# A change to a kernel

A Trainium2 kernel in raw Bass. Each change is traced through the code before it is run; then its result is given, and at the end why.

## The inputs

The reference program's inputs, by name, type and shape:

~~~text
x: float32 [1, 128, 256]
ctx_1024: float32 [1, 12544, 256]
L0_attn_w_attn: float32 [256, 768]
L0_attn_b_attn: float32 [768]
L0_attn_w_proj: float32 [256, 256]
L0_attn_b_proj: float32 [256]
L0_ffn_W: float32 [256, 256]
L0_ffn_b: float32 [256]
L0_ffn_V_r: float32 [256, 32]
L0_ffn_C: float32 [256, 32]
~~~

## The kernel

This version passes the check below. Lines that stand in the diff are not repeated here, as marked.

~~~python
from contextlib import ExitStack
import concourse.bass as bass
from concourse import mybir
F32 = mybir.dt.float32
F32R = mybir.dt.float32r
BF16 = mybir.dt.bfloat16
ALU = mybir.AluOpType
ACT = mybir.ActivationFunctionType
AX_X = mybir.AxisListType.X
P = 128
NHEAD = 16
EPS = 1e-5
MASKED = -1e30
STEP = 4
SLOTS = 8
RING = STEP * SLOTS
LAG = 3
SPLITS = 5
PROBS = 4
ENDING = 2
def perceiver_kernel(nc, x, ctx_rows, ctx_cols, w_qk, b_qk, w_v, b_v, w_proj, b_proj,
                     w_ffn, b_ffn, v_r, c_t, out):
    T, D = x.shape
    DC = D // P
    TILES = ctx_rows.shape[1] // D
    STEPS = -(-TILES // STEP)
    HD = D // NHEAD
    GROUPS = 4
# ... lines 29 to 36 stand in the diff
        return min(STEP, TILES - s * STEP)
    with ExitStack() as ctx:
        def sb(name, shape, dt=F32):
            return ctx.enter_context(nc.sbuf_tensor(name, shape, dt))
        def psum(name, shape):
            return ctx.enter_context(nc.psum_tensor(name, shape, F32))
        def sem(name):
# ... lines 44 to 50 stand in the diff
        normed = sb("normed", [P, D])
        normed_t = sb("normed_t", [P, DC, P])
        query_t = sb("query_t", [P, DC, P])
        bn = sb("bn", [P, 9])
        mean_var = sb("mean_var", [P, 2])
        minus_half = sb("minus_half", [P, 1])
        rstd = sb("rstd", [P, 1])
        rows_ring = sb("rows_ring", [P, RING, D])
        cols_ring = sb("cols_ring", [P, RING, DC, P])
        neg_max = sb("neg_max", [P, 2, STEP])
        sums = sb("sums", [P, 2, STEP])
        inv_sums = sb("inv_sums", [P, 2, STEP])
        probs = sb("probs", [P, PROBS, 2, STEP, P], F32R)
        rows_split = sb("rows_split", [P, SPLITS, STEP, 2, D], F32R)
        ident = sb("ident", [P, P])
        ident_bf = sb("ident_bf", [P, P], BF16)
# ... lines 67 to 72 stand in the diff
        bqk_sb = sb("bqk_sb", [P, 2 * DC])
        wv_sb = sb("wv_sb", [P, DC, D])
        bv_sb = sb("bv_sb", [1, D])
        wproj_sb = sb("wproj_sb", [P, DC, D])
# ... lines 77 to 110 stand in the diff
        stats_ready = sem("stats_ready")
        rstd_ready = sem("rstd_ready")
        normed_ready = sem("normed_ready")
        turned = sem("turned")
        turn_copied = sem("turn_copied")
        turn_copied_first = sem("turn_copied_first")
        scores_ready = sem("scores_ready")
        max_ready = sem("max_ready")
        exps_ready = sem("exps_ready")
        inverted = sem("inverted")
        probs_high = sem("probs_high")
        probs_ready = sem("probs_ready")
        rows_high = sem("rows_high")
        rows_ready = sem("rows_ready")
        summed = sem("summed")
        x1_ready = sem("x1_ready")
        x1_bias_ready = sem("x1_bias_ready")
        x2_ready = sem("x2_ready")
        x2_bias_ready = sem("x2_bias_ready")
        q_ready = sem("q_ready")
        k_ready = sem("k_ready")
        v_ready = sem("v_ready")
        q_copied = sem("q_copied")
        k_copied = sem("k_copied")
        parity_ready = sem("parity_ready")
        v_copied = sem("v_copied")
        head_scores_ready = sem("head_scores_ready")
        head_max_ready = sem("head_max_ready")
        shifted_ready = sem("shifted_ready")
        head_exp_ready = sem("head_exp_ready")
# ... lines 141 to 161 stand in the diff
            sp.dma_start(x0[:], x).then_inc(x_landed, 16)
            def load_cols(s):
                slot, n = s % SLOTS, tiles_of(s)
                if s >= SLOTS:
                    sp.wait_ge(scores_ready, s - SLOTS + 1)
                sp.dma_start(cols_ring[:, slot * STEP:slot * STEP + n].rearrange("p t c e -> p (t c e)"),
                             ctx_cols[:, s * STEP * D:(s * STEP + n) * D]).then_inc(cols_landed[slot], 16)
            def load_rows(s):
                slot, n = s % SLOTS, tiles_of(s)
                if s >= SLOTS:
                    sp.wait_ge(rows_ready, s - SLOTS + 1)
                sp.dma_start(rows_ring[:, slot * STEP:slot * STEP + n].rearrange("p t d -> p (t d)"),
                             ctx_rows[:, s * STEP * D:(s * STEP + n) * D]).then_inc(rows_landed[slot], 16)
            load_cols(0)
            load_cols(1)
            load_rows(0)
            for s in range(2, STEPS):
                load_cols(s)
                load_rows(s - 1)
            load_rows(STEPS - 1)
            for dst, src in weights:
                sp.dma_start(dst[:], src).then_inc(weights_landed, 16)
            sp.wait_ge(x3_ready, 1)
            sp.dma_start(out, x3[:]).then_inc(out_stored, 16)
            sp.wait_ge(out_stored, 16)
        @block.gpsimd
        def _(pool):
            pool.memset(ident[:], 0.0).then_inc(pool_step, 1)
            pool.memset(ident_bf[:], 0.0).then_inc(pool_step, 1)
            pool.memset(mask[:], 0.0).then_inc(pool_step, 1)
# ... lines 192 to 198 stand in the diff
            pool.affine_select(out=ident_bf[:], in_=ident_bf[:], compare_op=ALU.not_equal, fill=1.0, base=0,
                               pattern=[[-1, P]], channel_multiplier=1).then_inc(consts_ready, 1)
            pool.affine_select(out=mask[:], in_=mask[:], compare_op=ALU.is_ge, fill=MASKED, base=0,
                               pattern=[[-1, P]], channel_multiplier=1).then_inc(consts_ready, 1)
            pool.affine_select(out=in_head[:], in_=in_head[:], compare_op=ALU.is_ge, fill=0.0, base=0,
                               pattern=[[-HD, P // HD]], channel_multiplier=1).then_inc(pool_step, 1)
            pool.wait_ge(pool_step, 5)
            pool.affine_select(out=in_head[:], in_=in_head[:], compare_op=ALU.is_ge, fill=0.0, base=HD - 1,
                               pattern=[[HD, P // HD]], channel_multiplier=-1).then_inc(consts_ready, 1)
            pool.wait_ge(consts_ready, NCONSTS)
            def inverse_std(n):
# ... lines 210 to 225 stand in the diff
                for c in range(DC):
                    pe.wait_ge(normed_ready, DC * n + c + 1)
                    pe.transpose(turn[c][:, 0:P], normed[:, c * P:(c + 1) * P], ident[:]).then_inc(turned, 1)
            def score(s):
                n, slot = tiles_of(s), s % SLOTS
                into = scores[s % len(scores)]
                pe.wait_ge(cols_landed[slot], 16 * (s // SLOTS + 1))
                if s >= len(scores):
                    pe.wait_ge(probs_ready, s - len(scores) + 1)
                for t in range(n):
                    for c in range(DC):
                        last = pe.matmul(into[:, t * P:(t + 1) * P], cols_ring[:, slot * STEP + t, c, :],
                                         query_t[:, c, :], start=(c == 0), stop=(c == DC - 1))
                last.then_inc(scores_ready, 1)
            def weigh(s):
                n, b, pb = tiles_of(s), s % SPLITS, s % PROBS
                pe.wait_ge(rows_ready, s + 1)
                pe.wait_ge(probs_ready, s + 1)
                for t in range(n):
                    if s < STEPS - ENDING:
                        pe.matmul(weighted[:], probs[:, pb, 0, t, :],
                                  rows_split[:, b, t].rearrange("p i d -> p (i d)"),
                                  start=(s == 0 and t == 0), stop=False, skip_group_check=True)
                        last = pe.matmul(weighted[:, 0:D], probs[:, pb, 1, t, :], rows_split[:, b, t, 0, :],
                                         start=False, stop=(s == STEPS - ENDING - 1 and t == n - 1),
                                         skip_group_check=True)
                    else:
                        for i in range(2):
                            pe.matmul(weighted_end[:, 0:D], probs[:, pb, 0, t, :], rows_split[:, b, t, i, :],
                                      start=(s == STEPS - ENDING and t == 0 and i == 0), stop=False,
                                      skip_group_check=True)
                        last = pe.matmul(weighted_end[:, 0:D], probs[:, pb, 1, t, :], rows_split[:, b, t, 0, :],
                                         start=False, stop=(s == STEPS - 1 and t == n - 1), skip_group_check=True)
                last.then_inc(summed, 1)
            def keep_warm(count, into=turn[0][:]):
                for _ in range(count):
                    pe.matmul(into, warm[:, 0:P], warm[:, 0:into.shape[-1]], start=True, stop=True)
            def mask_scores(j):
                pe.matmul(head_scores[j][:], ident_bf[:], mask[:].unsqueeze(1).to_broadcast([P, HM, P]),
                          start=True, stop=False, skip_group_check=True)
            pe.wait_ge(warm_ready, 1)
            keep_warm(WARM_START)
            pe.wait_ge(consts_ready, NCONSTS)
            mask_scores(2)
            mask_scores(3)
            keep_warm(WARM_X)
            turn_normed(0)
            pe.wait_ge(turn_copied, 1)
            pe.wait_ge(turn_copied_first, 1)
            for s in range(STEPS + LAG):
                if s < STEPS:
                    score(s)
                if s >= LAG:
# ... lines 279 to 292 stand in the diff
                last.then_inc(q_ready if n < DC else k_ready, 1)
            def values(c):
# ... lines 295 to 353 stand in the diff
                act.wait_ge(turned, DC * n + 1)
                act.copy(dst[:, 0, :], turn[0][:, 0:P]).then_inc(turn_copied_first, 1)
            def split_rows(s):
                n, slot, b = tiles_of(s), s % SLOTS, s % SPLITS
                act.wait_ge(rows_landed[slot], 16 * (s // SLOTS + 1))
                if s >= SPLITS:
                    act.wait_ge(summed, s - SPLITS + 1)
                act.copy(rows_split[:, b, 0:n, 0, :], rows_ring[:, slot * STEP:slot * STEP + n, :])\
                   .then_inc(rows_high, 1)
            def exponents(s):
                n, b, on = tiles_of(s), s % 2, scores[s % len(scores)]
                act.wait_ge(max_ready, s + 1)
                if s >= 2:
                    act.wait_ge(inverted, s - 1)
                for t in range(n):
                    last = act.activation(on[:, t * P:(t + 1) * P], on[:, t * P:(t + 1) * P], ACT.Exp,
                                          bias=neg_max[:, b, t:t + 1], accum_out=sums[:, b, t:t + 1])
                last.then_inc(exps_ready, 1)
            copy_turn(0, query_t)
# ... lines 373 to 408 stand in the diff
            def link(ins):
# ... lines 410 to 429 stand in the diff
            dve.memset(warm[:], 0.0).then_inc(warm_ready, 1)
            dve.memset(bn[:, 6:8], 0.0).then_inc(eps_ready, 1)
# ... lines 432 to 438 stand in the diff
                dve.wait_ge(exps_ready, s + 1)
                dve.reciprocal(inv_sums[:, b, 0:n], sums[:, b, 0:n]).then_inc(inverted, 1)
            def maximum(s):
                n, b = tiles_of(s), s % 2
                dve.wait_ge(scores_ready, s + 1)
                if s >= 2:
                    dve.wait_ge(exps_ready, s - 1)
                dve.tensor_reduce(neg_max[:, b, 0:n],
                                  scores[s % len(scores)][:, 0:n * P].rearrange("p (t q) -> p t q", q=P),
                                  AX_X, ALU.max, negate=True).then_inc(max_ready, 1)
            def normalize(s):
                n, b, pb, on = tiles_of(s), s % 2, s % PROBS, scores[s % len(scores)]
                if s >= PROBS:
                    dve.wait_ge(summed, s - PROBS + 1)
                dve.wait_ge(inverted, s + 1)
                dve.tensor_tensor(probs[:, pb, 0, 0:n, :], on[:, 0:n * P].rearrange("p (t q) -> p t q", q=P),
                                  inv_sums[:, b, 0:n].unsqueeze(2).to_broadcast([P, n, P]),
                                  ALU.mult).then_inc(probs_high, 1)
                dve.wait_ge(probs_high, s + 1)
                for t in range(n):
                    last = dve.scalar_tensor_tensor(probs[:, pb, 1, t, :], on[:, t * P:(t + 1) * P],
                                                    inv_sums[:, b, t:t + 1], probs[:, pb, 0, t, :].bitcast(F32),
                                                    ALU.mult, ALU.subtract)
                last.then_inc(probs_ready, 1)
            for s in range(STEPS + 1):
                if s >= 1:
                    invert(s - 1)
                if s < STEPS:
                    maximum(s)
                if s >= 1:
                    normalize(s - 1)
            dve.wait_ge(consts_ready, NCONSTS)
            dve.tensor_reduce(parity[:], in_head[:].rearrange("p (h e) -> p e h", e=2), AX_X, ALU.add)\
               .then_inc(parity_ready, 1)
            dve.wait_ge(weights_landed, 16 * len(weights))
            dve.wait_ge(summed, STEPS - ENDING)
            link(dve.tensor_tensor(x0[:], weighted[:, D:2 * D], x0[:], ALU.add))
            link(dve.tensor_tensor(x0[:], weighted[:, 0:D], x0[:], ALU.add))
# ... lines 477 to 492 stand in the diff
                   .then_inc(exp_t_copied[j], 1)
# ... lines 494 to 527 stand in the diff
            dve.scalar_tensor_tensor(x3[:], ffn_ps[:, 0:D], rstd[:, 0:1], x2_bias[:], ALU.mult, ALU.add)\
               .then_inc(x3_ready, 1)
def kernel(**inputs):
    import numpy as np
    import concourse.bacc as bacc
    from concourse import mybir as mb
    from concourse.bass_utils import run_bass_kernel_spmd
    x = np.asarray(inputs["x"])[0]
    context = np.asarray(inputs["ctx_1024"])[0]
    w_attn = np.asarray(inputs["L0_attn_w_attn"])
    b_attn = np.asarray(inputs["L0_attn_b_attn"])
    D = x.shape[1]
# ... lines 540 to 545 stand in the diff
        "ctx_rows": tiles.transpose(1, 0, 2, 3).reshape(P, TILES * D),
# ... lines 547 to 559 stand in the diff
    nc = bacc.Bacc("TRN2", target_bir_lowering=False, num_devices=1)
    args = [nc.dram_tensor(name, a.shape, mb.dt.from_np(a.dtype), kind="ExternalInput").ap()
            for name, a in arrays.items()]
    out = nc.dram_tensor("out_dram", x.shape, mb.dt.from_np(x.dtype), kind="ExternalOutput").ap()
    perceiver_kernel(nc, *args, out)
    result = run_bass_kernel_spmd(nc, [arrays], core_ids=[0])
    return result.results[0]["out_dram"][None]
~~~

## The check

Each version is built for the chip and then run in the instruction-level simulator with its race detector on. The run must end, and the outputs must be finite and agree with the reference within bounds. A version can fail by a data race, a semaphore race, a deadlock, NaN or inf, wrong values, a read of memory that it has not written, or a refusal by the build. The simulator fills memory that was never written with NaN and refuses most reads of bytes that still belong to an earlier tile. The race detector takes semaphore waits and drains, with what follows from them, as order. Queue order serves between TensorE's matmuls and transposes, except in the row-tile case below; on another engine it does not order a compute instruction's write after an earlier compute instruction's read, whatever the distance. It also counts as data races, when nothing orders them, two engines on one PSUM bank and 32-partition quadrant, reads included; two matmuls from different row tiles of one tiling mode into one bank and quadrant; and two Pool instructions in which different Q7 cores both read or both write the same 16 partitions, the cores being counted from each operand's start partition. A wait on an engine's compute instruction covers its earlier compute instructions. Most reads of SBUF or PSUM bytes last written under another tensor's name are refused, padding included.

## Change 1, to the kernel above

~~~diff
--- before.py
+++ after.py
@@ -29,8 +29,7 @@
     HM = NHEAD // GROUPS
     def head_of(j, m):
         return (m // 2) * (NHEAD // DC) + 2 * j + m % 2
-    R = v_r.shape[-1]
-    HA = HD + 1
+    R = v_r.shape[0]
     SCALE = float(HD) ** -0.5
     assert T == P
     def tiles_of(s):
@@ -44,7 +43,6 @@
             return ctx.enter_context(nc.semaphore(name))
         x0 = sb("x0", [P, D])
         x1 = sb("x1", [P, D])
-        x2 = sb("x2", [P, D])
         x1_bias = sb("x1_bias", [P, D])
         x2_bias = sb("x2_bias", [P, D])
         x3 = sb("x3", [P, D])
@@ -67,6 +65,7 @@
         mask = sb("mask", [P, P], BF16)
         warm = sb("warm", [P, 512], BF16)
         ones = sb("ones", [1, P])
+        ones_pad = sb("ones_pad", [P, 2, 32])
         in_head = sb("in_head", [P, P // HD])
         parity = sb("parity", [P, 2])
         wqk_sb = sb("wqk_sb", [P, DC, 2 * DC, P])
@@ -77,34 +76,44 @@
         bproj_sb = sb("bproj_sb", [P, D])
         wffn_sb = sb("wffn_sb", [P, DC, D])
         bffn_sb = sb("bffn_sb", [P, D])
-        vr_sb = sb("vr_sb", [P, DC, R])
+        vr_sb = sb("vr_sb", [R, DC, P])
         ct_sb = sb("ct_sb", [R, D])
         q_t = sb("q_t", [P, DC, P])
         k_t = sb("k_t", [P, DC, 2, P])
-        v_ones = sb("v_ones", [P, NHEAD, HA])
+        bq_scaled = sb("bq_scaled", [P, DC])
+        v_pad = sb("v_pad", [P, DC, 2, HM, 32])
         head_max = sb("head_max", [P, GROUPS, HM])
         shifted = sb("shifted", [P, GROUPS, HM, P])
         head_exp = sb("head_exp", [P, GROUPS, HM, P])
         head_exp_t = sb("head_exp_t", [P, GROUPS, HM, P])
-        head_inv = sb("head_inv", [P, NHEAD])
-        y = sb("y", [P, NHEAD, HD])
+        inv_t = sb("inv_t", [P, DC, P])
         y_t = sb("y_t", [P, DC, P])
-        low_t = sb("low_t", [R, P])
+        proj_sums = sb("proj_sums", [P, DC])
+        proj_means = sb("proj_means", [P, DC])
+        wproj_centred = sb("wproj_centred", [P, DC, D])
+        x1_bias_sum = sb("x1_bias_sum", [P, 1])
+        x1_bias_mean = sb("x1_bias_mean", [P, 1])
+        x1_bias_centred = sb("x1_bias_centred", [P, D])
+        spent = sb("spent", [P, D])
+        x2_centred_t = sb("x2_centred_t", [P, DC, P])
         bank = [psum(f"bank{i}", [P, 512]) for i in range(8)]
         scores = [bank[0], bank[1], bank[6], bank[7], bank[5]]
         weighted, weighted_end = bank[2], bank[6]
         turn = [bank[5], bank[7]]
         head_scores = [bank[0], bank[1], bank[3], bank[4]]
-        q_ps, k_ps, v_ps = [bank[7], bank[1]], [bank[6], bank[5]], bank[2]
+        q_ps, k_ps, v_ps = [bank[6], bank[5]], [bank[5], bank[7]], bank[2]
+        low_rank_ps = bank[6]
         exp_t_ps = [bank[7], bank[6], bank[5], bank[0]]
-        y_ps = bank[2]
-        proj_ps, low_ps, ffn_ps = bank[3], bank[0], bank[4]
+        y_t_ps = [bank[2], bank[1]]
+        x2_ps, x2_t_ps, ffn_ps = bank[3], [bank[6], bank[7]], bank[4]
         x_landed = sem("x_landed")
         warm_ready = sem("warm_ready")
         rows_landed = [sem(f"rows_landed{i}") for i in range(SLOTS)]
         cols_landed = [sem(f"cols_landed{i}") for i in range(SLOTS)]
         weights_landed = sem("weights_landed")
         consts_ready = sem("consts_ready")
+        pads_ready = sem("pads_ready")
+        bq_scaled_ready = sem("bq_scaled_ready")
         pool_step = sem("pool_step")
         dve_step = sem("dve_step")
         eps_ready = sem("eps_ready")
@@ -141,21 +150,22 @@
         exp_turned = sem("exp_turned")
         exp_t_copied = [sem(f"exp_t_copied{j}") for j in range(GROUPS)]
         y_summed = sem("y_summed")
-        y_ready = sem("y_ready")
-        y_turned = sem("y_turned")
-        y_t_copied = sem("y_t_copied")
-        y_t_copied_first = sem("y_t_copied_first")
-        proj_ready = sem("proj_ready")
-        low_ready = sem("low_ready")
-        low_copied = sem("low_copied")
+        y_t_ready = sem("y_t_ready")
+        low_rank_ready = sem("low_rank_ready")
+        wffn_ready = sem("wffn_ready")
+        act_step = sem("act_step")
+        x1_bias_centred_ready = sem("x1_bias_centred_ready")
+        wproj_centred_ready = sem("wproj_centred_ready")
+        x2_t_ready = sem("x2_t_ready")
+        x2_t_copied = sem("x2_t_copied")
         ffn_ready = sem("ffn_ready")
         x3_ready = sem("x3_ready")
         out_stored = sem("out_stored")
         weights = [(wqk_sb, w_qk), (bqk_sb, b_qk), (wv_sb, w_v), (bv_sb, b_v),
                    (wproj_sb, w_proj), (bproj_sb, b_proj.to_broadcast([P, D])), (wffn_sb, w_ffn), (bffn_sb, b_ffn.to_broadcast([P, D])),
                    (vr_sb, v_r), (ct_sb, c_t)]
-        NCONSTS = 7
-        WARM_START, WARM_X, WARM_NORM1, WARM_HEADS, WARM_Y, WARM_NORM2 = 4, 2, 10, 2, 1, 4
+        NCONSTS = 6
+        WARM_START, WARM_X, WARM_NORM1, WARM_TURNS = 4, 2, 1, (2, 3, 0, 0)
         block = ctx.enter_context(nc.Block())
         @block.sync
         def _(sp):
@@ -192,7 +202,6 @@
             pool.memset(in_head[:], 1.0).then_inc(pool_step, 1)
             pool.memset(minus_half[:], -0.5).then_inc(consts_ready, 1)
             pool.memset(ones[:], 1.0).then_inc(consts_ready, 1)
-            pool.memset(v_ones[:], 1.0).then_inc(consts_ready, 1)
             pool.wait_ge(pool_step, 4)
             pool.affine_select(out=ident[:], in_=ident[:], compare_op=ALU.not_equal, fill=1.0, base=0,
                                pattern=[[-1, P]], channel_multiplier=1).then_inc(consts_ready, 1)
@@ -210,16 +219,20 @@
                 pool.wait_ge(stats_ready, n + 1)
                 pool.tensor_tensor(rstd[:], mean_var[:, 1:2], minus_half[:], ALU.pow).then_inc(rstd_ready, 1)
             inverse_std(0)
+            pool.memset(v_pad[:], 0.0).then_inc(pads_ready, 1)
+            pool.memset(ones_pad[:, 0, 0:HD], 1.0).then_inc(pads_ready, 1)
+            pool.memset(ones_pad[:, 0, HD:], 0.0).then_inc(pads_ready, 1)
+            pool.memset(ones_pad[:, 1, 0:HD], 0.0).then_inc(pads_ready, 1)
+            pool.memset(ones_pad[:, 1, HD:], 1.0).then_inc(pads_ready, 1)
             for s in range(STEPS):
                 n, slot, b = tiles_of(s), s % SLOTS, s % SPLITS
                 pool.wait_ge(rows_high, s + 1)
                 pool.tensor_tensor(rows_split[:, b, 0:n, 1, :], rows_ring[:, slot * STEP:slot * STEP + n, :],
                                    rows_split[:, b, 0:n, 0, :].bitcast(F32), ALU.subtract).then_inc(rows_ready, 1)
+            pool.wait_ge(weights_landed, 16 * len(weights))
+            pool.tensor_scalar(bq_scaled[:], bqk_sb[:, 0:DC], SCALE, None, ALU.mult).then_inc(bq_scaled_ready, 1)
             inverse_std(1)
             inverse_std(2)
-            pool.wait_ge(x2_ready, 1)
-            pool.wait_ge(weights_landed, 16 * len(weights))
-            pool.tensor_tensor(x2_bias[:], x2[:], bffn_sb[:], ALU.add).then_inc(x2_bias_ready, 1)
         @block.tensor
         def _(pe):
             def turn_normed(n):
@@ -279,14 +292,22 @@
                     weigh(s - LAG)
             pe.wait_ge(probs_ready, STEPS)
             mask_scores(0)
+            mask_scores(1)
             pe.wait_ge(weights_landed, 16 * len(weights))
             pe.wait_ge(x1_ready, 1)
+            for c in range(DC):
+                pe.matmul(low_rank_ps[:, c * D:(c + 1) * D], vr_sb[:, c, :], ct_sb[:], start=(c == 0),
+                          stop=(c == DC - 1), skip_group_check=True).then_inc(low_rank_ready, 1)
             pe.matmul(v_ps[:, 0:D], ones[:], bv_sb[:], start=True, stop=False, skip_group_check=True)
             keep_warm(WARM_NORM1)
             turn_normed(1)
             pe.wait_ge(turn_copied, 2)
             pe.wait_ge(turn_copied_first, 2)
             for n in [*range(DC, 2 * DC), *range(DC)]:
+                if n == 0:
+                    pe.wait_ge(wffn_ready, DC)
+                elif n == 1:
+                    pe.wait_ge(k_copied, 1)
                 ps = q_ps[n][:, 0:P] if n < DC else k_ps[n - DC][:, 0:P]
                 for c in range(DC):
                     last = pe.matmul(ps, wqk_sb[:, c, n, :], normed_t[:, c, :], start=(c == 0), stop=(c == DC - 1))
@@ -295,59 +316,68 @@
                 return pe.matmul(v_ps[:, 0:D], normed_t[:, c, :], wv_sb[:, c, :], start=False,
                                  stop=(c == DC - 1), skip_group_check=True)
             values(0)
-            pe.wait_ge(k_copied, 1)
-            pe.wait_ge(q_copied, 1)
+            pe.wait_ge(k_copied, DC)
+            pe.wait_ge(q_copied, DC)
             for j in range(GROUPS):
                 rows = slice(32 * j, 32 * j + 32)
                 for m in range(HM):
                     last = pe.matmul(head_scores[j][:, m * P:(m + 1) * P], q_t[rows, m // 2, :],
                                      k_t[rows, m // 2, m % 2, :], start=False, stop=True, skip_group_check=True)
                 last.then_inc(head_scores_ready, 1)
-                if j == 0:
-                    mask_scores(1)
-                elif j == 1:
+                if j == 1:
                     values(1).then_inc(v_ready, 1)
-            def weigh_values(j):
-                pe.wait_ge(exp_t_copied[j], 1)
-                for m in range(HM):
-                    h = head_of(j, m)
-                    last = pe.matmul(y_ps[:, h * HA:(h + 1) * HA], head_exp_t[:, j, m, :], v_ones[:, h, :],
-                                     start=True, stop=True, skip_group_check=True)
-                last.then_inc(y_summed, 1)
-            for j in range(GROUPS):
+            def turn_exps(j):
                 pe.wait_ge(head_exp_ready, j + 1)
                 for m in range(HM):
                     last = pe.transpose(exp_t_ps[j][:, m * P:(m + 1) * P], head_exp[:, j, m, :], ident[:])
                 last.then_inc(exp_turned, 1)
-                keep_warm(WARM_HEADS, y_ps[:, NHEAD * HA:])
-                if j >= 1:
-                    weigh_values(j - 1)
-                    if j < GROUPS - 1:
-                        keep_warm(WARM_HEADS, y_ps[:, NHEAD * HA:])
-            weigh_values(GROUPS - 1)
-            keep_warm(WARM_Y)
-            for c in range(DC):
-                pe.wait_ge(y_ready, c + 1)
-                pe.transpose(turn[c][:, 0:P], y[:].rearrange("p h d -> p (h d)")[:, c * P:(c + 1) * P], ident[:])\
-                  .then_inc(y_turned, 1)
-            pe.wait_ge(y_t_copied_first, 1)
-            pe.wait_ge(y_t_copied, 1)
-            for c in range(DC):
-                last = pe.matmul(proj_ps[:, 0:D], y_t[:, c, :], wproj_sb[:, c, :], start=(c == 0),
+            def weigh_values(j):
+                c, e = j // 2, j % 2
+                pe.wait_ge(exp_t_copied[j], 1)
+                for m in range(HM):
+                    pe.matmul(y_t_ps[c][32 * m:32 * m + 32, 0:P], v_pad[:, c, e, m, :], head_exp_t[:, j, m, :],
+                              start=(e == 0), stop=False, skip_group_check=True)
+                for m in range(HM):
+                    last = pe.matmul(y_t_ps[c][32 * m:32 * m + 32, P:2 * P], ones_pad[:, e, :],
+                                     head_exp_t[:, j, m, :], start=False, stop=(e == 1), skip_group_check=True)
+                last.then_inc(y_summed, 1)
+            turn_exps(0)
+            keep_warm(WARM_TURNS[0])
+            turn_exps(1)
+            keep_warm(WARM_TURNS[1])
+            turn_exps(2)
+            pe.wait_ge(v_copied, 2)
+            pe.wait_ge(pads_ready, 5)
+            weigh_values(0)
+            turn_exps(3)
+            weigh_values(1)
+            pe.wait_ge(x1_bias_centred_ready, 1)
+            pe.wait_ge(wproj_centred_ready, 1)
+            for c in range(DC):
+                pe.matmul(x2_t_ps[c][:, 0:P], x1_bias_centred[:, c * P:(c + 1) * P], ident[:], start=True,
+                          stop=False, skip_group_check=True)
+            pe.matmul(x2_ps[:, 0:D], ident[:], x1_bias[:], start=True, stop=False, skip_group_check=True)
+            weigh_values(2)
+            weigh_values(3)
+            def project_turned(c, i):
+                return pe.matmul(x2_t_ps[c][:, 0:P], wproj_centred[:, i, c * P:(c + 1) * P], y_t[:, i, :],
+                                 start=False, stop=(i == DC - 1), skip_group_check=True)
+            def project(i):
+                return pe.matmul(x2_ps[:, 0:D], y_t[:, i, :], wproj_sb[:, i, :], start=False,
+                                 stop=(i == DC - 1), skip_group_check=True)
+            pe.wait_ge(y_t_ready, 1)
+            project_turned(0, 0)
+            project(0)
+            project_turned(1, 0)
+            pe.wait_ge(y_t_ready, 2)
+            project_turned(0, 1).then_inc(x2_t_ready, 1)
+            project(1).then_inc(x2_ready, 1)
+            project_turned(1, 1).then_inc(x2_t_ready, 1)
+            for c in range(DC):
+                pe.wait_ge(x2_t_copied, c + 1)
+                last = pe.matmul(ffn_ps[:, 0:D], x2_centred_t[:, c, :], wffn_sb[:, c, :], start=(c == 0),
                                  stop=(c == DC - 1))
-            last.then_inc(proj_ready, 1)
-            keep_warm(WARM_NORM2)
-            turn_normed(2)
-            pe.wait_ge(turn_copied, 3)
-            pe.wait_ge(turn_copied_first, 3)
-            for c in range(DC):
-                last = pe.matmul(low_ps[0:R, 0:P], vr_sb[:, c, :], normed_t[:, c, :], start=(c == 0),
-                                 stop=(c == DC - 1))
-            last.then_inc(low_ready, 1)
-            for c in range(DC):
-                pe.matmul(ffn_ps[:, 0:D], normed_t[:, c, :], wffn_sb[:, c, :], start=(c == 0), stop=False)
-            pe.wait_ge(low_copied, 1)
-            pe.matmul(ffn_ps[:, 0:D], low_t[:], ct_sb[:], start=False, stop=True).then_inc(ffn_ready, 1)
+            last.then_inc(ffn_ready, 1)
         @block.scalar
         def _(act):
             def copy_turn(n, dst):
@@ -373,36 +403,57 @@
             for s in range(STEPS):
                 split_rows(s)
                 exponents(s)
+            act.wait_ge(weights_landed, 16 * len(weights))
+            act_links = [0]
+            def act_link(ins):
+                act_links[0] += 1
+                ins.then_inc(act_step, 1)
+                act.wait_ge(act_step, act_links[0])
+            for c in range(DC):
+                act_link(act.activation(spent[:], wproj_sb[:, c, :], ACT.Identity, accum_out=proj_sums[:, c:c + 1]))
+            act_link(act.mul(proj_means[:], proj_sums[:], -1.0 / D))
+            for c in range(DC):
+                last = act.activation(wproj_centred[:, c, :], wproj_sb[:, c, :], ACT.Identity,
+                                      bias=proj_means[:, c:c + 1])
+            last.then_inc(wproj_centred_ready, 1)
             copy_turn(1, normed_t)
-            act.wait_ge(weights_landed, 16 * len(weights))
+            act.wait_ge(x1_bias_ready, 1)
+            act_link(act.activation(spent[:], x1_bias[:], ACT.Identity, accum_out=x1_bias_sum[:]))
+            act_link(act.mul(x1_bias_mean[:], x1_bias_sum[:], -1.0 / D))
+            act.activation(x1_bias_centred[:], x1_bias[:], ACT.Identity, bias=x1_bias_mean[:])\
+               .then_inc(x1_bias_centred_ready, 1)
+            act.wait_ge(bq_scaled_ready, 1)
             for c in range(DC):
                 act.wait_ge(q_ready, c + 1)
-                last = act.activation(q_t[:, c, :], q_ps[c][:, 0:P], ACT.Identity, bias=bqk_sb[:, c:c + 1])
-            last.then_inc(q_copied, 1)
-            act.wait_ge(v_ready, 1)
-            act.copy(v_ones[:, :, 0:HD], v_ps[:, 0:D].rearrange("p (h d) -> p h d", h=NHEAD)).then_inc(v_copied, 1)
+                act.activation(q_t[:, c, :], q_ps[c][:, 0:P], ACT.Identity, bias=bq_scaled[:, c:c + 1], scale=SCALE)\
+                   .then_inc(q_copied, 1)
+            def exps_by_head(j):
+                act.wait_ge(head_max_ready, j + 1)
+                for m in range(HM):
+                    last = act.activation(head_exp[:, j, m, :], head_scores[j][:, m * P:(m + 1) * P], ACT.Exp,
+                                          bias=head_max[:, j, m:m + 1])
+                last.then_inc(head_exp_ready, 1)
+            def exps_shifted(j):
+                act.wait_ge(shifted_ready, j - 1)
+                act.activation(head_exp[:, j], shifted[:, j], ACT.Exp).then_inc(head_exp_ready, 1)
             def copy_exp_t(j):
                 act.wait_ge(exp_turned, j + 1)
                 act.copy(head_exp_t[:, j].rearrange("p m q -> p (m q)"), exp_t_ps[j][:])\
                    .then_inc(exp_t_copied[j], 1)
-            for j in range(GROUPS):
-                if j % 2 == 0:
-                    act.wait_ge(head_max_ready, j // 2 + 1)
-                    for m in range(HM):
-                        last = act.activation(head_exp[:, j, m, :], head_scores[j][:, m * P:(m + 1) * P], ACT.Exp,
-                                              bias=head_max[:, j, m:m + 1], scale=SCALE)
-                    last.then_inc(head_exp_ready, 1)
-                else:
-                    act.wait_ge(shifted_ready, j // 2 + 1)
-                    act.activation(head_exp[:, j], shifted[:, j], ACT.Exp, scale=SCALE).then_inc(head_exp_ready, 1)
-                if j == 2:
-                    copy_exp_t(1)
+            exps_by_head(0)
+            exps_by_head(1)
+            act.wait_ge(v_ready, 1)
+            act.wait_ge(pads_ready, 5)
+            v_view = v_ps[:, 0:D].rearrange("p (c e m d) -> p c e m d", c=DC, e=2, d=HD)
+            for e in range(2):
+                act.copy(v_pad[:, :, e, :, e * HD:(e + 1) * HD], v_view[:, :, e]).then_inc(v_copied, 1)
+            exps_shifted(2)
+            exps_shifted(3)
+            copy_exp_t(2)
             copy_exp_t(3)
-            act.wait_ge(y_turned, 1)
-            act.copy(y_t[:, 0, :], turn[0][:, 0:P]).then_inc(y_t_copied_first, 1)
-            copy_turn(2, normed_t)
-            act.wait_ge(low_ready, 1)
-            act.copy(low_t[:], low_ps[0:R, 0:P]).then_inc(low_copied, 1)
+            for c in range(DC):
+                act.wait_ge(x2_t_ready, c + 1)
+                act.copy(x2_centred_t[:, c, :], x2_t_ps[c][:, 0:P]).then_inc(x2_t_copied, 1)
         @block.vector
         def _(dve):
             link_count = [0]
@@ -410,20 +461,23 @@
                 link_count[0] += 1
                 ins.then_inc(dve_step, 1)
                 dve.wait_ge(dve_step, link_count[0])
+            def add_low_rank(c):
+                dve.wait_ge(low_rank_ready, c + 1)
+                dve.tensor_tensor(wffn_sb[:, c, :], low_rank_ps[:, c * D:(c + 1) * D], wffn_sb[:, c, :], ALU.add)\
+                   .then_inc(wffn_ready, 1)
             def layer_norm(n, src):
-                link(dve.bn_stats(bn[:, 0:6], src[:]))
+                link(dve.bn_stats(bn[:, 0:6], src))
                 dve.bn_aggr(mean_var[:], bn[:]).then_inc(stats_ready, 1)
                 dve.wait_ge(stats_ready, n + 1)
-                if n < 2:
-                    dve.wait_ge(rstd_ready, n + 1)
+                if n == 2:
+                    return
+                if n == 1:
+                    add_low_rank(0)
+                dve.wait_ge(rstd_ready, n + 1)
                 for c in range(DC):
                     half = slice(c * P, (c + 1) * P)
-                    if n < 2:
-                        dve.tensor_scalar(normed[:, half], src[:, half], mean_var[:, 0:1], rstd[:, 0:1],
-                                          ALU.subtract, ALU.mult).then_inc(normed_ready, 1)
-                    else:
-                        dve.tensor_scalar(normed[:, half], src[:, half], mean_var[:, 0:1], None, ALU.subtract)\
-                           .then_inc(normed_ready, 1)
+                    dve.tensor_scalar(normed[:, half], src[:, half], mean_var[:, 0:1], rstd[:, 0:1],
+                                      ALU.subtract, ALU.mult).then_inc(normed_ready, 1)
             def copy_turn(n, dst):
                 dve.wait_ge(turned, DC * n + 2)
                 dve.tensor_copy(dst[:, 1, :], turn[1][:, 0:P]).then_inc(turn_copied, 1)
@@ -432,7 +486,7 @@
             dve.memset(bn[:, 8:9], EPS * D).then_inc(eps_ready, 1)
             dve.wait_ge(eps_ready, 2)
             dve.wait_ge(x_landed, 16)
-            layer_norm(0, x0)
+            layer_norm(0, x0[:])
             copy_turn(0, query_t)
             def invert(s):
                 n, b = tiles_of(s), s % 2
@@ -477,16 +531,17 @@
             dve.wait_ge(summed, STEPS)
             dve.tensor_tensor(x1[:], weighted_end[:, 0:D], x0[:], ALU.add).then_inc(x1_ready, 1)
             dve.wait_ge(x1_ready, 1)
-            layer_norm(1, x1)
+            layer_norm(1, x1[:])
             dve.tensor_tensor(x1_bias[:], x1[:], bproj_sb[:], ALU.add).then_inc(x1_bias_ready, 1)
             copy_turn(1, normed_t)
+            add_low_rank(1)
             dve.wait_ge(parity_ready, 1)
             for c in range(DC):
                 dve.wait_ge(k_ready, c + 1)
                 for e in range(2):
                     last = dve.tensor_scalar(k_t[:, c, e, :], k_ps[c][:, 0:P], bqk_sb[:, DC + c:DC + c + 1],
                                              parity[:, e:e + 1], ALU.add, ALU.mult)
-            last.then_inc(k_copied, 1)
+                last.then_inc(k_copied, 1)
             def copy_exp_t(j):
                 dve.wait_ge(exp_turned, j + 1)
                 dve.tensor_copy(head_exp_t[:, j].rearrange("p m q -> p (m q)"), exp_t_ps[j][:])\
@@ -494,34 +549,22 @@
             for j in range(GROUPS):
                 dve.wait_ge(head_scores_ready, j + 1)
                 s_view = head_scores[j][:].rearrange("p (m k) -> p m k", k=P)
-                if j % 2 == 0:
-                    link(dve.tensor_reduce(head_max[:, j, :], s_view, AX_X, ALU.max, negate=True))
-                    dve.tensor_scalar(head_max[:, j, :], head_max[:, j, :], SCALE, None, ALU.mult)\
-                       .then_inc(head_max_ready, 1)
+                if j < 2:
+                    dve.tensor_reduce(head_max[:, j, :], s_view, AX_X, ALU.max, negate=True).then_inc(head_max_ready, 1)
                 else:
                     link(dve.tensor_reduce(head_max[:, j, :], s_view, AX_X, ALU.max))
                     dve.tensor_tensor(shifted[:, j], s_view,
                                       head_max[:, j, :].unsqueeze(2).to_broadcast([P, HM, P]),
                                       ALU.subtract).then_inc(shifted_ready, 1)
-                    if j == 1:
-                        copy_exp_t(0)
-            copy_exp_t(2)
-            dve.wait_ge(y_summed, GROUPS)
-            y_view = y_ps[:, 0:NHEAD * HA].rearrange("p (h a) -> p h a", a=HA)
-            link(dve.reciprocal(head_inv[:], y_view[:, :, HD]))
-            for c in range(DC):
-                half = slice(c * (NHEAD // DC), (c + 1) * (NHEAD // DC))
-                dve.tensor_tensor(y[:, half], y_view[:, half, 0:HD],
-                                  head_inv[:, half].unsqueeze(2).to_broadcast([P, NHEAD // DC, HD]),
-                                  ALU.mult).then_inc(y_ready, 1)
-            dve.wait_ge(y_turned, 2)
-            dve.tensor_copy(y_t[:, 1, :], turn[1][:, 0:P]).then_inc(y_t_copied, 1)
-            dve.wait_ge(proj_ready, 1)
-            dve.wait_ge(x1_bias_ready, 1)
-            dve.tensor_tensor(x2[:], proj_ps[:, 0:D], x1_bias[:], ALU.add).then_inc(x2_ready, 1)
+            copy_exp_t(0)
+            copy_exp_t(1)
+            for c in range(DC):
+                dve.wait_ge(y_summed, 2 * c + 2)
+                link(dve.reciprocal(inv_t[:, c, :], y_t_ps[c][:, P:2 * P]))
+                dve.tensor_tensor(y_t[:, c, :], y_t_ps[c][:, 0:P], inv_t[:, c, :], ALU.mult).then_inc(y_t_ready, 1)
             dve.wait_ge(x2_ready, 1)
-            layer_norm(2, x2)
-            copy_turn(2, normed_t)
+            layer_norm(2, x2_ps[:, 0:D])
+            dve.tensor_tensor(x2_bias[:], x2_ps[:, 0:D], bffn_sb[:], ALU.add).then_inc(x2_bias_ready, 1)
             dve.wait_ge(ffn_ready, 1)
             dve.wait_ge(x2_bias_ready, 1)
             dve.wait_ge(rstd_ready, 3)
@@ -540,6 +583,9 @@
     DC, TILES = D // P, context.shape[0] // P
     def chunked(w):
         return np.ascontiguousarray(w.reshape(-1, P, w.shape[-1]).transpose(1, 0, 2))
+    dims = np.arange(D).reshape(DC, 2 * DC, 2, D // NHEAD)
+    by_group = dims.transpose(1, 0, 2, 3).reshape(D)
+    by_pair = dims.reshape(DC, DC, 2, 2, D // NHEAD).transpose(1, 0, 3, 2, 4).reshape(D)
     tiles = context.reshape(TILES, P, DC, P)
     arrays = {
         "x": x,
@@ -547,13 +593,13 @@
         "ctx_cols": tiles.transpose(3, 0, 2, 1).reshape(P, TILES * D),
         "w_qk": chunked(w_attn[:, 0:2 * D]).reshape(P, DC, 2 * DC, P),
         "b_qk": b_attn[0:2 * D].reshape(2 * DC, P).T,
-        "w_v": chunked(w_attn[:, 2 * D:]),
-        "b_v": b_attn[None, 2 * D:],
-        "w_proj": chunked(np.asarray(inputs["L0_attn_w_proj"])),
+        "w_v": chunked(w_attn[:, 2 * D:][:, by_group]),
+        "b_v": b_attn[None, 2 * D:][:, by_group],
+        "w_proj": chunked(np.asarray(inputs["L0_attn_w_proj"])[by_pair]),
         "b_proj": np.asarray(inputs["L0_attn_b_proj"])[None],
         "w_ffn": chunked(np.asarray(inputs["L0_ffn_W"]).T),
         "b_ffn": np.asarray(inputs["L0_ffn_b"])[None],
-        "v_r": chunked(np.asarray(inputs["L0_ffn_V_r"])),
+        "v_r": np.asarray(inputs["L0_ffn_V_r"]).T.reshape(-1, DC, P),
         "c_t": np.asarray(inputs["L0_ffn_C"]).T,
     }
     arrays = {f"{name}_dram": np.ascontiguousarray(a) for name, a in arrays.items()}
~~~

### Trace

**Step 1. The diff in order.**
- `R = v_r.shape[0]`; `HA` and `x2` removed.
- New SBUF: `ones_pad`, `bq_scaled`, `v_pad`, `inv_t`, `wproj_centred`, `x1_bias_centred`, `spent`, `x2_centred_t` and small sums. `v_ones`, `y`, `low_t`, `head_inv` go.
- Banks: `q_ps` 6, 5; `k_ps` 5, 7; `low_rank_ps` 6; `y_t_ps` 2, 1; `x2_ps` 3; `x2_t_ps` 6, 7; `ffn_ps` 4.
- New semaphores include `low_rank_ready`, `wffn_ready`, `pads_ready`, `act_step`, `x2_t_ready`; `NCONSTS` is 6.
- Pool: pad memsets, scaled q bias, `x2_bias` add removed.
- TensorE: both low-rank products formed before norm 1, y formed transposed, projection centred.
- ScalarE: centring of `wproj_sb` and `x1_bias`, new exponent and copy order.
- VectorE: `add_low_rank`, norm 2 statistics from PSUM, `x2_bias` add.
- Host: permuted `w_v`, `b_v`, `w_proj`; transposed `v_r`.

**Step 2. Shapes and constants.** The host `v_r` becomes `[R, DC, P]`, so `vr_sb[:, c, :]` is `[R, P]` and `ct_sb` is `[R, D]`: the product is `[P, D]`, the shape of `wffn_sb[:, c, :]`. The two products fill `c * D:(c + 1) * D`; two parts within a 512-column bank mean D = 256, DC = 2, HD = 16, HM = 4. `NCONSTS` falls by one with the `v_ones` memset: minus_half, ones and four selects make 6. The count agrees.

**Step 3. Low-rank accumulation flags.** Does the second product need its own start? The first has `start=(c == 0)`, which clears the bits of bank 6. The second writes columns 256:512 with clear bits and overwrites. The Trainium skill's PSUM page describes exactly that: a matmul without the first flag overwrites where the bit is clear. Values are right here.

**Step 4. Who used bank 6 before.** `weighted_end` is bank 6, last read by `dve.tensor_tensor(x1[:], weighted_end[:, 0:D], ...)`, which increments `x1_ready`. TensorE executes `pe.wait_ge(x1_ready, 1)` before the products. The older scores in bank 6 are covered by `probs_ready` at `STEPS`. Entry into the bank is ordered.

**Step 5. Who reads bank 6 next.** Each product carries `.then_inc(low_rank_ready, 1)`: the c=0 product gives 1, the c=1 product gives 2. In `layer_norm(1, ...)`, `add_low_rank(0)` does `dve.wait_ge(low_rank_ready, c + 1)`, so it waits for 1, then reads `low_rank_ps[:, 0:D]`. Does anything order the c=1 matmul, which writes `low_rank_ps[:, D:2 * D]` in the same bank on all four quadrants, against that read?
- VectorE's earlier waits after `x1_ready` are on its own `dve_step` and `stats_ready`. None comes from TensorE.
- TensorE waits for nothing from VectorE between `x1_ready` and the c=1 matmul; its next such wait is `normed_ready` 3 in `turn_normed(1)`, which is later in the stream.
- A wait for value 1 covers the c=0 matmul and earlier work, not the matmul after it.

So the c=1 write and the c=0 read are unordered in both directions. Their columns differ, but the Trainium skill's PSUM page says that a TensorE write and a VectorE access in one bank and quadrant collide even at disjoint columns. The check counts that as a data race. The statistics work before the read makes overlap unlikely in time, but it is no synchronisation with TensorE.

**Step 6. The second addition.** `add_low_rank(1)` waits for 2 and follows `copy_turn(1)`, which waited on `turned` 4. It is ordered. `q_ps[0]` then takes bank 6 only after `pe.wait_ge(wffn_ready, DC)`, so the exit from the bank is closed as well.

**Step 7. Banks 5 and 7 in q and k.** k chunk 0 enters bank 5 after `turn_copied_first` 2; k chunk 1 enters bank 7 after `turn_copied` 2. q chunk 1 reuses bank 5 after `k_copied` 1. No cycle appears: VectorE reaches the k copies after `add_low_rank(1)`, which needs only finished TensorE work. `parity_ready` comes earlier.

**Step 8. Turned exponentials.** They use banks 7, 6, 5, 0. `k_copied` DC and `q_copied` DC free the first three; `head_exp_ready` frees bank 0. `keep_warm` on bank 5 precedes `turn_exps(2)`. `x2_t_ps[0]` (6) and `x2_t_ps[1]` (7) follow the waits on `exp_t_copied[1]` and `[0]` in `weigh_values`. No conflict.

**Step 9. y in transposed form.** For c=0, m=2: output partitions 64:96 of bank 2, lhsT `[128, 32]`, start at e=0. The bits of that quadrant clear, and the `ones_pad` product at columns 128:256 overwrites first and adds for e=1. VectorE waits for `y_summed` 2 before reading bank 2, while later groups write bank 1. Bank 1 was freed by `exps_by_head(1)`, before the `exp_t_copied[2]` copy on ScalarE. The v read of bank 2 is covered by `v_copied` 2. Every padding column is initialised before use: `pads_ready` 5 precedes both the ScalarE copies and the TensorE reads.

**Step 10. Tail.** `proj_means` and `x1_bias_mean` are read after `act_link` waits. TensorE's read of `x1_bias` follows `x1_bias_centred_ready`, issued after ScalarE waited on `x1_bias_ready`. `x2_ps` bank 3 is read after its last matmul, `x2_ready` 1. `x2_t_ps[0]` and `[1]` lie in separate banks, so reading the first during the second is clean. The removed Pool wait on `x2_ready` has its consumer moved to VectorE, which waits itself. `rstd` for n=2 is reached through `stats_ready` 3 and `rstd_ready` 3.

**Step 11. Forecast.** Nothing found points to a hang, bad values or an unwritten read. The low-rank pair is different: one bank, an increment per half, and a reader that waits only for the first half. The missing order holds on every schedule, so the detector should report bank 6 between the second low-rank matmul and `add_low_rank(0)`. The expected first failure is a data race.

Verdict before the run: it fails with a data race (chance of passing: 9 in 100).

### Result

The version failed with a data race.

~~~text
PsumBankConflict: PSUM bank conflict (core 0): DVE READ(bank6) and the earlier PE WRITE(bank6) both use PSUM bank 6, partitions 0-31, and nothing orders them: the earlier instruction is PE instruction #412 and engine DVE is only synchronized with PE instructions through #411.
Prior Instruction I-752 :  PE Matmult out=[dt.float32@bank6_set+256:[[512, 128], [1, 256]]] in=[dt.float32@ct_sb_set:[[256, 32], [1, 256]], dt.float32@vr_sb_set+128:[[256, 32], [1, 128]]] start_tensor_calc=False stop_tensor_calc=True tile_size=(32, 128) tile_position=(0, 0)  update:S[low_rank_ready]++1
Current Instruction I-1488 : DVE TensorTensor wait:S[low_rank_ready]>=1 out=[dt.float32@wffn_sb_set:[[512, 128], [1, 256]]] in=[dt.float32@bank6_set:[[512, 128], [1, 256]], dt.float32@wffn_sb_set:[[512, 128], [1, 256]]] op=AluOpType.add  update:S[wffn_ready]++1
~~~

## Trying a fix

Step 5 found this fault: I-752, PE #412, is the c=1 product writing bank6 from column 256, while I-1488 is `add_low_rank(0)` waiting only for `low_rank_ready` 1, hence synchronized through #411. Both additions must wait for all DC products.

~~~diff
--- before.py
+++ after.py
@@ -463,5 +463,5 @@
                 dve.wait_ge(dve_step, link_count[0])
             def add_low_rank(c):
-                dve.wait_ge(low_rank_ready, c + 1)
+                dve.wait_ge(low_rank_ready, DC)
                 dve.tensor_tensor(wffn_sb[:, c, :], low_rank_ps[:, c * D:(c + 1) * D], wffn_sb[:, c, :], ALU.add)\
                    .then_inc(wffn_ready, 1)
~~~

Waiting for 2 puts both bank 6 products before either VectorE read. TensorE issues them after `x1_ready`, before it needs any `normed_ready` of norm 1, so no cycle arises; `wffn_ready` still guards the exit to `q_ps[0]`. No count or space total changes. A recount of the head and tail banks shows no second race, but the build stopped early in a large change, so a hidden value or ordering fault remains the main risk. Chance of passing: 88 in 100.

The patched version passed the check.

The run confirms that no conflict is reported once both additions wait for DC products; the patched version was not run on a chip. The patch cures the fault and gives up only the first addition's permission to start before the second product ends. A wait for DC placed just before `add_low_rank(0)` would also serve. "Both additions must wait for all DC products" is too strict: the second addition already waited for 2, and the other direction is also an order, with TensorE waiting for `wffn_ready` 1 before the c=1 product. "the build stopped early" is false: the race detector stopped the failing version in its simulator run.

## Why change 1 failed

Two engines on one PSUM bank and quadrant need an order between them, even at disjoint columns; the check and the Trainium skill's PSUM page both say so. Before the change the low-rank result had one increment, `last.then_inc(low_ready, 1)`, and ScalarE read the bank only after `act.wait_ge(low_ready, 1)`, so every write there was complete.

On a chip the hazard is real by the PSUM page: accesses that overlap in time raise `PSUM_COLLISION`, and the reader mostly gets wrong data. TensorE can issue both products straight after `x1_ready`, while VectorE first runs two statistics instructions. Whether the accesses would meet is therefore unsettled, and it was not run on a chip.

The trace in hindsight. The forecast of the trace was right. Step 5 decided it and holds: it named the pair of accesses that the run reported. Its next TensorE wait, `normed_ready` 3, recounts as 2 * 1 + 0 + 1. The shape inferred in step 2, D = 256, is confirmed by the column offset of the write. The remark in step 5 that overlap is "unlikely in time" is an estimate that was not run. The simulator pass of the patched version turned up no conflict in the later bank handoffs traced in steps 6 to 10, and no second fault appeared.

To carry over. When several matmuls fill different columns of one PSUM bank, check another engine's read of that bank against every matmul that writes a quadrant it reads, not only against the write of its own columns. Either the read waits for that matmul, or the matmul waits for the read.
